# A change to a kernel

A Trainium2 kernel in Tile for eight cores. Each change is traced through the code before it is run; then its result is given, and at the end why.

## The inputs

From the reference program:

~~~python
kernel_name = 'mk_xattn_ffn_d1_seqx_r2_09bacb'
~~~

The reference program's inputs, by name, type and shape, before any split over the cores:

~~~text
x: bfloat16 [2, 2048, 512]
ctx_1024: bfloat16 [2, 128, 512]
L0_xattn_Wq: bfloat16 [512, 512]
L0_xattn_bq: bfloat16 [512]
L0_xattn_Wk: bfloat16 [512, 512]
L0_xattn_bk: bfloat16 [512]
L0_xattn_Wv: bfloat16 [512, 512]
L0_xattn_bv: bfloat16 [512]
L0_xattn_Wo: bfloat16 [512, 512]
L0_xattn_bo: bfloat16 [512]
L0_ffn_router_w: bfloat16 [16, 512]
L0_ffn_correction_bias: bfloat16 [16]
L0_ffn_gate_w: bfloat16 [16, 512, 128]
L0_ffn_up_w: bfloat16 [16, 512, 128]
L0_ffn_down_w: bfloat16 [16, 128, 512]
L0_ffn_shared_gate_w: bfloat16 [1024, 512]
L0_ffn_shared_up_w: bfloat16 [1024, 512]
L0_ffn_shared_down_w: bfloat16 [512, 1024]
~~~

## The kernel

This version passes the check below.

~~~python
import numpy as np
import ml_dtypes
import concourse.bass as bass
from concourse import mybir
from concourse.libnrt import PhysicalAddress
from concourse.replica_groups import get_dma_mask_from_physical, logical_to_physical_core_id
F32 = mybir.dt.float32
BF = mybir.dt.bfloat16
ALU = mybir.AluOpType
ACTF = mybir.ActivationFunctionType
AX = mybir.AxisListType
L = 2048
SCALE = 0.25 / 512.0
EPS = 1e-5
def input_shard_spec():
    return {
        "x": ("core_a", ("core_b", "hbm"), None),
        "ctx_1024": ("core_a", None, None),
    }
def _constants():
    n = np.arange(L)
    h = np.zeros(L)
    odd = n % 2 == 1
    h[odd] = (2.0 / L) / np.tan(np.pi * n[odd] / L)
    q = np.arange(128)
    idx = (128 * np.arange(16)[None, :, None] + q[None, None, :] - q[:, None, None]) % L
    t = -h[idx].astype(np.float32)
    hi = t.astype(ml_dtypes.bfloat16)
    lo = (t - hi.astype(np.float32)).astype(ml_dtypes.bfloat16)
    hilb = np.stack([hi, lo], 1).reshape(128, 2 * 2048)
    sel = np.zeros((2, 80, 3, 48))
    for r in range(8):
        b, qq = divmod(r, 4)
        for m in range(2):
            for c in range(5):
                g = (4 * qq - 1 + m + c) % 16
                for v, i in enumerate((g, 15 - g, (16 - g) % 16)):
                    sel[b, 10 * r + 5 * m + c, v, i] += 1
                    sel[b, 10 * r + 5 * m + c, v, [16 + i, 32 + i]] += 1 - 2 * m
    sel = sel.reshape(2 * 80, 144).astype(np.float32)
    pick = np.zeros((4, 16, 5))
    for qq in range(4):
        for a in range(5):
            pick[qq, (4 * qq - 1 + a) % 16, a] = 1
    pick = pick.reshape(64, 5).astype(ml_dtypes.bfloat16)
    return hilb, sel, pick
def kernel(tc, ins, outs):
    nc = tc.nc
    out = outs[0]
    groups = [list(range(8))]
    hilb_np, sel_np, pick_np = _constants()
    hilb_d = nc.inline_tensor(hilb_np, name="c_hilb")
    sel_d = nc.inline_tensor(sel_np, name="c_sel")
    pick_d = nc.inline_tensor(pick_np, name="c_pick")
    gsk = nc.dram_tensor("gsk", [128 * 770], F32)
    combd = nc.dram_tensor("combd", [16, 512], BF)
    pid_sp = nc.sync.partition_id()
    V, A, P, G, SP = nc.vector, nc.scalar, nc.tensor, nc.gpsimd, nc.sync
    from contextlib import ExitStack
    with ExitStack() as es:
        es.enter_context(tc.manual_schedule())
        wp = es.enter_context(tc.sbuf_pool(name="wp", bufs=1))
        ps = es.enter_context(tc.psum_pool(name="ps", bufs=1))
        natcm = tc.sbuf_pool(name="nat", bufs=1)
        nat = natcm.__enter__()
        EARLY = {"sg_n", "su_n", "sd_n", "hilb", "sk", "wk_t", "wq_t", "wv_t", "wqT", "gsb", "wo_t", "x_t", "xT",
                 "rsb", "nmb", "ahi", "alo", "khi", "klo", "k32", "ctxT", "ctx_t", "prodb", "prod", "lnb", "vocT2", "bo_b", "xcT", "s32", "v32", "vT"}
        def T(shape, dt, name, **kw):
            return (nat if name in EARLY else wp).tile(shape, dt, name=name, **kw)
        def PS(name, dt=F32, cols=512, tag="t"):
            return ps.tile([128, cols], dt, name=name, tag=tag, bufs=4)
        anti = T([128, 128], BF, "anti")
        ident = T([128, 128], BF, "ident")
        ident32 = T([128, 128], F32, "ident32")
        onehot = T([128, 10, 10], F32, "onehot")
        blk = T([16, 16, 16], F32, "blk")
        inv512b = T([128, 128], BF, "inv512b")
        ones32 = T([128, 16], F32, "ones32")
        inv512 = T([128, 1], F32, "inv512")
        epsc = T([128, 1], F32, "epsc")
        warm = T([128, 512], BF, "warm", tag="wv")
        V.memset(warm[:], 0.0)
        V.memset(epsc[:], EPS)
        V.memset(inv512b[:], 1.0 / 512)
        V.memset(inv512[:], 1.0 / 512)
        V.memset(ones32[:], 1.0)
        def pat(t, pattern, base, mult):
            G.memset(t, 0.0)
            G.affine_select(out=t, in_=t, compare_op=ALU.not_equal, fill=1.0, base=base, pattern=pattern,
                            channel_multiplier=mult)
        pat(anti[:], [[1, 128]], -127, 1)
        pat(ident[:], [[-1, 128]], 0, 1)
        pat(ident32[:], [[-1, 128]], 0, 1)
        pat(blk[:], [[-1, 16], [0, 16]], 0, 1)
        G.memset(onehot[:], 0.0)
        for c in range(10):
            G.memset(onehot[:, c, c:c + 1], 1.0)
        gsb = T([128, 768], F32, "gsb")
        G.memset(gsb[:, 0:128], 0.0)
        G.memset(gsb[:, 640:768], 0.0)
        dT = T([10, 256], F32, "dT")
        G.memset(dT[:, 128:129], 0.0)
        A.preload_act_table_set("natural_log_exp_and_others")
        ctx_t = T([128, 512], BF, "ctx_t")
        SP.dma_start(out=ctx_t[:], in_=ins["ctx_1024"][0])
        wk_t = T([128, 4, 512], BF, "wk_t", tag="re")
        SP.dma_start(out=wk_t[:], in_=ins["L0_xattn_Wk"][:, :].rearrange("(p k) n -> p k n", p=128))
        wq_t = T([128, 4, 512], BF, "wq_t")
        SP.dma_start(out=wq_t[:], in_=ins["L0_xattn_Wq"][:, :].rearrange("(p k) n -> p k n", p=128))
        bkv = T([128, 2, 4], BF, "bkv")
        A.dma_start(out=bkv[:, 0, :], in_=ins["L0_xattn_bk"][:].rearrange("(p j) -> p j", j=4))
        x_t = T([128, 4, 512], BF, "x_t")
        SP.dma_start(out=x_t[:], in_=ins["x"][0].rearrange("(i p) c -> p i c", p=128))
        A.dma_start(out=bkv[:, 1, :], in_=ins["L0_xattn_bv"][:].rearrange("(p j) -> p j", j=4))
        bo_c = T([128, 4], BF, "bo_c")
        A.dma_start(out=bo_c[:], in_=ins["L0_xattn_bo"][:].rearrange("(p k) -> p k", k=4))
        rw_n = T([16, 512], BF, "rw_n")
        A.dma_start(out=rw_n[:], in_=ins["L0_ffn_router_w"][:, :])
        wv_t = T([128, 4, 512], BF, "wv_t")
        SP.dma_start(out=wv_t[:], in_=ins["L0_xattn_Wv"][:, :].rearrange("(p k) n -> p k n", p=128))
        bo_b = T([128, 512], BF, "bo_b")
        SP.dma_start(out=bo_b[:], in_=ins["L0_xattn_bo"][:].partition_broadcast(128))
        wo_t = T([128, 4, 512], BF, "wo_t")
        SP.dma_start(out=wo_t[:], in_=ins["L0_xattn_Wo"][:, :].rearrange("(p k) n -> p k n", p=128))
        hilb = T([128, 2, 16, 128], BF, "hilb")
        SP.dma_start(out=hilb[:], in_=hilb_d[:, :].rearrange("p (h d r) -> p h d r", h=2, d=16))
        sel = T([80, 3, 48], F32, "sel")
        SP.dma_start(out=sel[:].rearrange("r v c -> r (v c)"), in_=sel_d[bass.ds(pid_sp // 4 * 80, 80), :])
        pick = T([16, 5], BF, "pick")
        SP.dma_start(out=pick[:], in_=pick_d[bass.ds(pid_sp % 4 * 16, 16), :])
        cb_b = T([128, 16], BF, "cb_b")
        SP.dma_start(out=cb_b[:], in_=ins["L0_ffn_correction_bias"][:].partition_broadcast(128))
        sg_n = T([128, 8, 512], BF, "sg_n")
        su_n = T([128, 8, 512], BF, "su_n")
        sd_n = T([128, 4, 1024], BF, "sd_n")
        sg_v = ins["L0_ffn_shared_gate_w"][:, :].rearrange("(j q) c -> q j c", q=128)
        su_v = ins["L0_ffn_shared_up_w"][:, :].rearrange("(j q) c -> q j c", q=128)
        SP.dma_start(out=sg_n[:, 0:4], in_=sg_v[:, 0:4])
        def rsqrt(dst, var, name, n, scale=1.0):
            ln = T([128, n], F32, name, **({"tag": "rc"} if n == 512 else {}))
            A.activation(ln[:], var, ACTF.Ln, bias=epsc[:], scale=scale)
            A.activation(dst, ln[:], ACTF.Exp, scale=-0.5)
        def cols4(w, k, j):
            return w[:, k, :].rearrange("p (q j) -> p j q", j=4)[:, j, :]
        def csplit(w, k):
            return w.rearrange("t (p k) -> t k p", k=4)[:, k, :]
        pwarm = PS("p_warm", tag="acc")
        for i in range(5):
            P.matmul(pwarm[:], warm[:, 0:128], warm[:], start=True, stop=True)
        p1 = PS("p_ctx", BF, 1024)
        for k in range(4):
            P.transpose(p1[:, 128 * k:128 * k + 128], csplit(ctx_t[:], k), anti[:])
        ctxT = T([128, 4, 128], BF, "ctxT")
        V.tensor_copy(ctxT[:], p1[:, 0:512].rearrange("p (k s) -> p k s", k=4))
        for i in range(4):
            P.matmul(pwarm[:, 0:256], warm[:, 0:128], warm[:, 0:256], start=True, stop=True)
        bkv32 = T([128, 2, 4], F32, "bkv32")
        V.tensor_copy(bkv32[:, 0], bkv[:, 0])
        pk = PS("p_k")
        for j in range(4):
            for k in range(4):
                P.matmul(pk[:, 128 * j:128 * j + 128], cols4(wk_t, k, j), ctxT[:, k, :], start=k == 0, stop=k == 3)
        k32 = T([128, 4, 128], F32, "k32", tag="ra")
        V.tensor_tensor(k32[:], pk[:].rearrange("p (j s) -> p j s", j=4),
                        bkv32[:, 0, :].unsqueeze(2).to_broadcast([128, 4, 128]), ALU.add)
        khi = T([128, 4, 128], BF, "khi")
        A.copy(khi[:], k32[:])
        klo = T([128, 4, 128], BF, "klo")
        V.tensor_tensor(klo[:], k32[:], khi[:], ALU.subtract)
        wqT = T([128, 4, 4, 128], BF, "wqT")
        for h in range(2):
            pw = PS(f"p_wq{h}", BF, 1024)
            for jj in range(2):
                for k in range(4):
                    o = 128 * (4 * jj + k)
                    P.transpose(pw[:, o:o + 128], cols4(wq_t, k, 2 * h + jj), ident[:])
            (A.copy, V.tensor_copy)[h](wqT[:, 2 * h:2 * h + 2], pw[:].rearrange("p (j k c) -> p j k c", j=2, k=4))
        xT = T([128, 4, 512], BF, "xT")
        st1 = T([128, 4, 6], F32, "st1")
        mv1 = T([128, 4, 2], F32, "mv1")
        for i in range(2):
            V.bn_stats(st1[:, i, :], x_t[:, i, :])
        for h in range(2):
            px = PS(f"p_x{h}", BF, 1024, tag="acc")
            for kk in range(2):
                for i in range(4):
                    o = 512 * kk + 128 * i
                    P.transpose(px[:, o:o + 128], csplit(x_t[:, i, :], 2 * h + kk), ident[:])
            A.copy(xT[:, 2 * h:2 * h + 2, :], px[:].rearrange("p (k t) -> p k t", k=2))
        for i in range(2, 4):
            V.bn_stats(st1[:, i, :], x_t[:, i, :])
        for i in range(4):
            V.bn_aggr(mv1[:, i, :], st1[:, i, :])
        nmean = T([128, 4], BF, "nmean")
        V.tensor_scalar(nmean[:], mv1[:, :, 0], -1.0, None, ALU.mult)
        rs1 = T([128, 4], F32, "rs1")
        pa = PS("p_a")
        for k in range(4):
            for j in range(4):
                P.matmul(pa[:, 128 * k:128 * k + 128], wqT[:, j, k, :], khi[:, j, :], start=j == 0, stop=False)
                P.matmul(pa[:, 128 * k:128 * k + 128], wqT[:, j, k, :], klo[:, j, :], start=False, stop=j == 3)
        ahi = T([128, 4, 128], BF, "ahi")
        pav = pa[:].rearrange("p (k s) -> p k s", k=4)
        A.copy(ahi[:], pav)
        rsqrt(rs1[:], mv1[:, :, 1], "rs1l", 4)
        alo = T([128, 4, 128], BF, "alo")
        V.tensor_tensor(alo[:], pav, ahi[:], ALU.subtract)
        rs1h = T([128, 2, 4], BF, "rs1h")
        V.tensor_copy(rs1h[:, 0], rs1[:])
        V.tensor_tensor(rs1h[:, 1], rs1[:], rs1h[:, 0], ALU.subtract)
        asum32 = T([128, 128], F32, "asum32")
        V.tensor_reduce(asum32[:], pa[:].rearrange("p (k s) -> p s k", k=4), AX.X, ALU.add)
        asum = T([128, 128], BF, "asum")
        V.tensor_copy(asum[:], asum32[:])
        pgs = [PS(f"p_g{v}") for v in range(2)]
        halves = [slice(256 * v, 256 * v + 256) for v in range(2)]
        for v in range(2):
            for k in range(4):
                P.matmul(pgs[v][:, 0:256], ahi[:, k, :], xT[:, k, halves[v]], start=k == 0, stop=False)
        pmb = PS("p_mb", tag="acc")
        for i in range(4):
            P.matmul(pmb[:, 128 * i:128 * i + 128], nmean[:, i:i + 1].to_broadcast([128, 128]), ident[:], start=True, stop=True)
        nmb = T([128, 512], BF, "nmb")
        A.copy(nmb[:], pmb[:])
        prs = PS("p_rs", tag="acc")
        for i in range(4):
            for h in range(2):
                P.matmul(prs[:, 128 * i:128 * i + 128], rs1h[:, h, i:i + 1].to_broadcast([128, 128]), ident[:], start=h == 0, stop=h == 1)
        rsb = T([128, 512], F32, "rsb", tag="rc")
        A.copy(rsb[:], prs[:])
        gdst = gsk[0:128 * 768].rearrange("(s f) -> s f", f=768)
        for v in range(2):
            for k in range(4):
                P.matmul(pgs[v][:, 0:256], alo[:, k, :], xT[:, k, halves[v]], start=False, stop=False)
            P.matmul(pgs[v][:, 0:256], asum[:], nmb[:, halves[v]], start=False, stop=True)
            V.tensor_tensor(gsb[:, 128 + 256 * v:384 + 256 * v], pgs[v][:, 0:256], rsb[:, halves[v]], ALU.mult)
            SP.dma_start(out=gdst[:, 384 * v:384 * v + 384], in_=gsb[:, 384 * v:384 * v + 384])
        sk = T([128, 2, 640], F32, "sk")
        SP.dma_start(out=sk[:, 0, :], in_=bass.AP(gsk, 127, [[767, 128], [1, 640]]))
        SP.dma_start(out=sk[:, 1, :], in_=bass.AP(gsk, 1, [[769, 128], [1, 640]]))
        xb = T([128, 4, 512], F32, "xb")
        for i in range(4):
            G.tensor_tensor(xb[:, i, :], x_t[:, i, :], bo_b[:], ALU.add)
        xcT = T([128, 4, 512], BF, "xcT", tag="re")
        for k in range(4):
            G.tensor_tensor(xcT[:, k, :], xT[:, k, :], nmb[:], ALU.add)
        SP.dma_start(out=sg_n[:, 4:8], in_=sg_v[:, 4:8])
        SP.dma_start(out=su_n[:, 0:4], in_=su_v[:, 0:4])
        ga, ua, da = [], [], []
        def load_experts(q, upto):
            es_ = slice(4 * q, 4 * q + 4)
            if len(ga) <= q:
                ga.append(T([128, 4, 4, 128], BF, f"ga{q}"))
                SP.dma_start(out=ga[q][:], in_=ins["L0_ffn_gate_w"][es_].rearrange("e (p k) h -> p e k h", p=128))
                ua.append(T([128, 4, 4, 128], BF, f"ua{q}"))
                SP.dma_start(out=ua[q][:], in_=ins["L0_ffn_up_w"][es_].rearrange("e (p k) h -> p e k h", p=128))
            if upto == 3:
                da.append(T([128, 4, 512], BF, f"da{q}"))
                SP.dma_start(out=da[q][:], in_=ins["L0_ffn_down_w"][es_].rearrange("e h c -> h e c"))
        sgT = T([128, 8, 4, 128], BF, "sgT")
        suT = T([128, 8, 4, 128], BF, "suT")
        sdT = T([128, 8, 512], BF, "sdT")
        def shared_batch(n, ev):
            w, h = divmod(n, 4)
            pp = PS(f"p_s{n}", BF, 1024, tag="acc")
            for jj in range(2):
                for k in range(4):
                    o = 128 * (4 * jj + k)
                    j = 2 * h + jj
                    src = sd_n[:, k, 128 * j:128 * j + 128] if w == 2 else csplit((sg_n, su_n)[w][:, j, :], k)
                    P.transpose(pp[:, o:o + 128], src, ident[:])
            if w == 2:
                ev(sdT[:, 2 * h:2 * h + 2, :], pp[:].rearrange("p (j c) -> p j c", j=2))
            else:
                ev((sgT, suT)[w][:, 2 * h:2 * h + 2], pp[:].rearrange("p (j k c) -> p j k c", j=2, k=4))
        V.tensor_copy(bkv32[:, 1], bkv[:, 1])
        pv = PS("p_v", tag="acc")
        for j in range(4):
            for k in range(4):
                P.matmul(pv[:, 128 * j:128 * j + 128], cols4(wv_t, k, j), ctxT[:, k, :], start=k == 0, stop=k == 3)
        rwc = T([16, 512], F32, "rwc", tag="rd")
        rsum = T([16, 2], F32, "rsum")
        A.activation(rwc[:], rw_n[:], ACTF.Identity, accum_out=rsum[:, 0:1])
        A.mul(rsum[:, 1:2], rsum[:, 0:1], -1.0 / 512)
        A.activation(rwc[:], rw_n[:], ACTF.Identity, bias=rsum[:, 1:2])
        rwh = T([16, 2, 512], BF, "rwh")
        A.copy(rwh[:, 0], rwc[:])
        v32 = T([128, 4, 128], F32, "v32", tag="rb")
        V.tensor_tensor(v32[:], pv[:].rearrange("p (j s) -> p j s", j=4),
                        bkv32[:, 1, :].unsqueeze(2).to_broadcast([128, 4, 128]), ALU.add)
        vT = T([128, 2, 4, 128], BF, "vT")
        V.tensor_copy(vT[:, 0], v32[:])
        V.tensor_tensor(vT[:, 1], v32[:], vT[:, 0], ALU.subtract)
        V.tensor_tensor(rwh[:, 1], rwc[:], rwh[:, 0], ALU.subtract)
        shared_batch(0, A.copy)
        pvo = PS("p_vo", tag="acc")
        for h in range(2):
            for j in range(4):
                P.matmul(pvo[:], vT[:, h, j, :], wo_t[:, j, :], start=h == 0 and j == 0, stop=h == 1 and j == 3)
        prw = PS("p_rw", BF, 1024, tag="acc")
        for h in range(2):
            for k in range(4):
                P.transpose(prw[:, 64 * h + 16 * k:64 * h + 16 * k + 16], csplit(rwh[:, h, :], k), ident[0:16, 0:16])
        rwT = T([128, 2, 4, 16], BF, "rwT")
        A.copy(rwT[:].rearrange("p h k e -> p (h k e)"), prw[:, 0:128])
        vo = T([128, 512], BF, "vo", tag="wv")
        A.copy(vo[:], pvo[:])
        st2 = T([128, 4, 6], F32, "st2")
        mv2 = T([128, 4, 2], F32, "mv2")
        for i in range(4):
            V.bn_stats(st2[:, i, :], xb[:, i, :])
        vst = T([128, 6], F32, "vst")
        vmv = T([128, 2], F32, "vmv")
        V.bn_stats(vst[:], pvo[:])
        V.bn_aggr(vmv[:], vst[:])
        voc = T([128, 512], BF, "voc")
        vocl = T([128, 512], BF, "vocl")
        V.tensor_scalar(voc[:], pvo[:], vmv[:, 0:1], None, ALU.subtract)
        V.scalar_tensor_tensor(vocl[:], pvo[:], vmv[:, 0:1], voc[:], ALU.subtract, ALU.subtract)
        plog = PS("p_log")
        plv = plog[:, 0:64].rearrange("p (i e) -> p i e", i=4)
        for h in range(2):
            for k in range(4):
                P.matmul(plv, bo_c[:, k:k + 1].to_broadcast([128, 128]),
                         rwT[:, h, k, :].unsqueeze(1).to_broadcast([128, 4, 16]), start=h == 0 and k == 0, stop=False)
        for i in range(4):
            for h in range(2):
                for k in range(4):
                    P.matmul(plog[:, 16 * i:16 * i + 16], xT[:, k, 128 * i:128 * i + 128], rwT[:, h, k, :], start=False, stop=False)
        pd = PS("p_d")
        for c in range(10):
            o = 128 * (c % 5)
            P.matmul(pd[0:10, 0:128], onehot[:, c, :], sk[:, c // 5, o:o + 128], start=c == 0, stop=c == 9)
        V.tensor_copy(dT[:, 0:128], pd[0:10, 0:128])
        V.tensor_copy(dT[:, 129:256], pd[0:10, 127:0:-1])
        pvt = PS("p_vt", BF, 1024, tag="acc")
        for h in range(2):
            for k in range(4):
                P.transpose(pvt[:, 512 * h + 128 * k:512 * h + 128 * k + 128], csplit((voc, vocl)[h][:], k), ident[:])
        vocT2 = T([128, 2, 4, 128], BF, "vocT2")
        A.mul(vocT2[:, 0].rearrange("p k s -> p (k s)"), pvt[:, 0:512], 2.0)
        V.tensor_scalar(vocT2[:, 1].rearrange("p k s -> p (k s)"), pvt[:, 512:1024], 2.0, None, ALU.mult)
        pgq = PS("p_gq")
        hl = [(h, g, k) for (h, g) in ((0, 0), (0, 1), (1, 0)) for k in range(4)]
        for k in range(4):
            P.matmul(pgq[:], vocT2[:, 0, k, :], xT[:, k, :], start=k == 0, stop=False)
        def value_products():
            pq = PS("p_q", tag="acc")
            for k in range(4):
                P.matmul(pgq[:], vocT2[:, 1, k, :], xT[:, k, :], start=False, stop=False)
            for n, (h, g, k) in enumerate(hl):
                P.matmul(pq[:, 0:128], vocT2[:, h, k, :], vocT2[:, g, k, :], start=n == 0, stop=n == 11)
            for h in range(2):
                for k in range(4):
                    P.matmul(pq[:, 128:129], vocT2[:, h, k, :], bo_c[:, k:k + 1], start=h == 0 and k == 0, stop=h == 1 and k == 3)
            for n, (h, g, k) in enumerate(hl):
                P.matmul(pq[:, 144:160], vocT2[:, h, k, :], rwT[:, g, k, :], start=n == 0, stop=n == 11)
            return pq
        def value_tail(pq):
            qh = T([128, 2, 128], BF, "qh")
            V.tensor_scalar(qh[:, 0], pq[:, 0:128], 0.25, None, ALU.mult)
            V.scalar_tensor_tensor(qh[:, 1], pq[:, 0:128], 0.25, qh[:, 0], ALU.mult, ALU.subtract)
            vbo2 = T([128, 1], F32, "vbo2")
            V.tensor_copy(vbo2[:], pq[:, 128:129])
            vorw = T([128, 2, 16], BF, "vorw")
            V.tensor_scalar(vorw[:, 0], pq[:, 144:160], 0.5, None, ALU.mult)
            V.scalar_tensor_tensor(vorw[:, 1], pq[:, 144:160], 0.5, vorw[:, 0], ALU.mult, ALU.subtract)
            return qh, vbo2, vorw
        dall = T([80, 256], F32, "dall")
        with tc.collective(replica_groups=groups, shared_outs=[dall[:]], sems=1) as cc:
            (recv,) = cc.sems
            inc = cc.remote_dma_broadcast_einops(dall[:], dT[:], remote_sem=recv, repeat="R p c -> S (R p) c")
            cc.wait_inc(recv, inc, acquire=[dall[:]])
        for i in range(4):
            V.bn_aggr(mv2[:, i, :], st2[:, i, :])
        bst = T([128, 6], F32, "bst")
        bmv = T([128, 2], F32, "bmv")
        V.bn_stats(bst[:], bo_b[:])
        V.bn_aggr(bmv[:], bst[:])
        mv2h = T([128, 2, 4], BF, "mv2h")
        V.tensor_copy(mv2h[:, 0], mv2[:, :, 1])
        V.tensor_tensor(mv2h[:, 1], mv2[:, :, 1], mv2h[:, 0], ALU.subtract)
        boc = T([128, 4], F32, "boc")
        V.tensor_scalar(boc[:], bo_c[:], bmv[:, 0:1], None, ALU.subtract)
        gate = T([1, 4], F32, "gate")
        SP.dma_start(out=gate[:], in_=dall[0:1, 0:4])
        SP.dma_start(out=su_n[:, 4:8], in_=su_v[:, 4:8])
        SP.dma_start(out=sd_n[:], in_=ins["L0_ffn_shared_down_w"][:, :].rearrange("(m p) h -> p m h", p=128))
        load_experts(0, 2)
        shared_batch(1, A.copy)
        shared_batch(2, A.copy)
        zf = T([128, 2, 32], BF, "zf")
        pz, py = PS("p_z"), PS("p_y")
        for (t, c0, c1) in ((pz, 16, 48), (py, 0, 16)):
            for n, (v, lo, wd) in enumerate(((0, 0, 128), (2, 0, 1), (1, 128, 128))):
                P.matmul(t[0:wd, 0:c1 - c0], dall[:, lo:lo + wd], sel[:, v, c0:c1], start=n == 0, stop=n == 2 and t is pz)
        V.tensor_copy(zf[:, 0], pz[:, 0:32])
        V.tensor_tensor(zf[:, 1], pz[:, 0:32], zf[:, 0], ALU.subtract)
        for (hz, hh) in ((0, 0), (0, 1), (1, 0)):
            for d in range(16):
                P.matmul(py[:, 0:16], hilb[:, hh, d, :], zf[:, hz, 16 - d:32 - d], start=False, stop=hz == 1 and d == 15)
        corr = T([128, 16], F32, "corr")
        V.tensor_copy(corr[:], py[:, 0:16])
        pc = PS("p_c")
        pyv = pc[0:16, 0:128]
        P.transpose(pyv, corr[:], ident32[:])
        cT = T([16, 128], F32, "cT")
        NEG = -3.0e38
        cand = T([16, 16], F32, "cand")
        tmp1 = T([16, 128], F32, "tmp1")
        V.max(cand[:, 0:8], pyv)
        V.match_replace(tmp1[:], cand[:, 0:8], pyv, NEG)
        V.max(cand[:, 8:16], tmp1[:])
        cb = T([16, 16, 16], F32, "cb")
        V.tensor_tensor(cb[:], cand[:].unsqueeze(1).to_broadcast([16, 16, 16]), blk[:], ALU.mult)
        shared_batch(3, A.copy)
        A.copy(cT[:], pyv)
        shared_batch(4, A.copy)
        pt = PS("p_t")
        P.matmul(pt[0:16, 0:256], ones32[0:16, 0:16], cb[:].rearrange("p a b -> p (a b)"), start=True, stop=True)
        v16 = T([16, 16], F32, "v16")
        tmp2 = T([16, 256], F32, "tmp2")
        nmx = T([16, 1], F32, "nmx")
        e15 = T([16, 15], F32, "e15")
        den = T([16, 1], F32, "den")
        eall = T([16, 128], F32, "eall")
        rden = T([16, 1], F32, "rden")
        wsel = T([16, 128], F32, "wsel")
        wbf = T([16, 2, 128], BF, "wbf")
        V.max(v16[:, 0:8], pt[0:16, 0:256])
        V.match_replace(tmp2[:], v16[:, 0:8], pt[0:16, 0:256], NEG)
        V.tensor_scalar(nmx[:], v16[:, 0:1], -SCALE, None, ALU.mult)
        V.max(v16[:, 8:16], tmp2[:])
        A.activation(eall[:], cT[:], ACTF.Exp, bias=nmx[:], scale=SCALE)
        A.activation(e15[:], v16[:, 0:15], ACTF.Exp, bias=nmx[:], scale=SCALE, accum_out=den[:])
        V.scalar_tensor_tensor(wsel[:], cT[:], v16[:, 14:15], eall[:], ALU.is_ge, ALU.mult)
        V.reciprocal(rden[:], den[:])
        V.tensor_scalar(wbf[:, 0], wsel[:], rden[:], None, ALU.mult)
        V.scalar_tensor_tensor(wbf[:, 1], wsel[:], rden[:], wbf[:, 0], ALU.mult, ALU.subtract)
        pq = value_products()
        shared_batch(5, A.copy)
        w1 = T([1, 2, 640], BF, "w1")
        for h in range(2):
            pwa, pwb = PS(f"p_wa{h}", tag="t" if h == 0 else "acc"), PS(f"p_wb{h}", tag="t" if h == 0 else "acc")
            for a in range(5):
                dst = pwa[0:1, 128 * a:128 * a + 128] if a < 3 else pwb[0:1, 128 * a - 384:128 * a - 256]
                P.matmul(dst, pick[:, a:a + 1], wbf[:, h], start=True, stop=True)
            V.tensor_copy(w1[:, h, 0:384], pwa[0:1, 0:384])
            A.copy(w1[:, h, 384:640], pwb[0:1, 0:256])
        qh, vbo2, vorw = value_tail(pq)
        sTf = T([128, 2, 512], BF, "sTf")
        sT, sTl = sTf[:, 0], sTf[:, 1]
        w1a = w1[:]
        for h in range(2):
            (SP, A)[h].dma_start(out=sTf[:, h], in_=bass.AP(w1a.tensor, w1a.offset + 640 * h + 1, [[w1a.ap[0][0], 1], [1, 128], [1, 512]]))
        load_experts(0, 3)
        for q in range(1, 4):
            load_experts(q, 3)
        for n in range(6, 12):
            shared_batch(n, A.copy if n % 2 else V.tensor_copy)
        pe2 = PS("p_e2")
        for i in range(4):
            for h in range(2):
                P.matmul(pe2[:, 128 * i:128 * i + 128], mv2h[:, h, i:i + 1].to_broadcast([128, 128]), ident[:], start=i == 0 and h == 0, stop=False)
        px1 = [PS(f"p_x1{k}", tag="acc") for k in range(4)]
        for k in range(2):
            P.matmul(px1[k][:], ident[:], xcT[:, k, :], start=True, stop=False)
        P.matmul(pgq[:], qh[:, 0, :], sT, start=False, stop=False)
        P.matmul(pgq[:], qh[:, 1, :], sT, start=False, stop=False)
        P.matmul(pgq[:], qh[:, 0, :], sTl, start=False, stop=True)
        for k in range(2, 4):
            P.matmul(px1[k][:], ident[:], xcT[:, k, :], start=True, stop=False)
        for k in (3, 0, 1, 2):
            P.matmul(px1[k][:], csplit(voc[:], k), sT, start=False, stop=True)
        prodb = T([128, 512], BF, "prodb")
        prod = T([128, 512], F32, "prod", tag="rb")
        s32 = T([128, 512], F32, "s32", tag="ra")
        G.tensor_tensor(s32[:], sT, sTl, ALU.add)
        V.scalar_tensor_tensor(prodb[:], pgq[:], vbo2[:], sT, ALU.add, ALU.mult)
        V.scalar_tensor_tensor(prod[:], pgq[:], vbo2[:], s32[:], ALU.add, ALU.mult)
        P.matmul(pe2[:], inv512b[:], prodb[:], start=False, stop=True)
        for i in range(4):
            for n, (a, h) in enumerate(((sT, 0), (sT, 1), (sTl, 0))):
                P.matmul(plog[:, 16 * i:16 * i + 16], a[:, 128 * i:128 * i + 128], vorw[:, h, :], start=False, stop=False)
        for i in range(4):
            P.matmul(plog[:, 64 + i:65 + i], prod[:, 128 * i:128 * i + 128], inv512[:], start=False, stop=i == 3)
        x1f = T([128, 512], F32, "x1f", tag="rd")
        A.activation(x1f[:], px1[3][:], ACTF.Identity, bias=boc[:, 3:4])
        pwarm2 = PS("p_warm2", tag="t")
        rstdb = T([128, 512], F32, "rstdb")
        rsqrt(rstdb[:], pe2[:], "lnb", 512)
        vcol = T([128, 4], F32, "vcol")
        V.tensor_tensor(vcol[:], plog[:, 64:68], mv2[:, :, 1], ALU.add)
        xhT = T([128, 4, 512], BF, "xhT")
        for i in range(6):
            P.matmul(pwarm2[:, 0:256], ident[:], xcT[:, 0, 0:256], start=True, stop=True)
        G.tensor_tensor(xhT[:, 3, :], x1f[:], rstdb[:], ALU.mult)
        for k in range(3):
            V.scalar_tensor_tensor(xhT[:, k, :], px1[k][:], boc[:, k:k + 1], rstdb[:], ALU.add, ALU.mult)
        rs2 = T([128, 4], F32, "rs2")
        rsqrt(rs2[:], vcol[:], "rs2l", 4)
        A.preload_act_table_set("silu_and_others")
        route = []
        def R(eng, fn, *a, **kw):
            route.append(lambda: getattr(eng, fn)(*a, **kw))
        lg = T([128, 4, 16], F32, "lg")
        th = T([128, 4, 16], F32, "th")
        sc = T([128, 4, 16], F32, "sc")
        R(V, "tensor_tensor", lg[:], plv, rs2[:].unsqueeze(2).to_broadcast([128, 4, 16]), ALU.mult)
        R(A, "activation", th[:], lg[:], ACTF.Tanh, scale=0.5)
        R(V, "tensor_scalar", sc[:], th[:], 0.5, 0.5, ALU.mult, ALU.add)
        cb32 = T([128, 16], F32, "cb32")
        R(V, "tensor_copy", cb32[:], cb_b[:])
        sb = T([128, 4, 16], F32, "sb")
        R(V, "tensor_tensor", sb[:], sc[:], cb32[:].unsqueeze(1).to_broadcast([128, 4, 16]), ALU.add)
        def second(src, n, name):
            v = src.rearrange("p n (a b) -> p n a b", a=2)
            mx = T([128, n, 2], F32, name + "mx")
            mn = T([128, n, 2], F32, name + "mn")
            R(V, "tensor_tensor", mx[:], v[:, :, :, 0], v[:, :, :, 1], ALU.max)
            R(V, "tensor_tensor", mn[:], v[:, :, :, 0], v[:, :, :, 1], ALU.min)
            t1 = T([128, n], F32, name + "t1")
            a = T([128, n], F32, name + "a")
            b = T([128, n], F32, name + "b")
            R(V, "tensor_tensor", t1[:], mx[:, :, 0], mx[:, :, 1], ALU.max)
            R(V, "tensor_tensor", a[:], mx[:, :, 0], mx[:, :, 1], ALU.min)
            R(V, "tensor_tensor", b[:], mn[:, :, 0], mn[:, :, 1], ALU.max)
            R(V, "tensor_tensor", a[:], a[:], b[:], ALU.max)
            return t1, a
        t1, t2 = second(sb[:].rearrange("p i (g e) -> p (i g) e", g=4), 16, "ra")
        gs = T([128, 16], F32, "gs")
        R(V, "tensor_tensor", gs[:], t1[:], t2[:], ALU.add)
        _, g2 = second(gs[:].rearrange("p (i g) -> p i g", g=4), 4, "rb")
        gm = T([128, 4, 4], F32, "gm")
        R(V, "tensor_tensor", gm[:], gs[:].rearrange("p (i g) -> p i g", g=4), g2[:].unsqueeze(2).to_broadcast([128, 4, 4]), ALU.is_ge)
        R(V, "tensor_scalar", gm[:], gm[:], -1.0, 1.0e30, ALU.add, ALU.mult)
        msk = T([128, 4, 16], F32, "msk")
        R(V, "tensor_tensor", msk[:].rearrange("p i (g e) -> p (i g) e", g=4), sb[:].rearrange("p i (g e) -> p (i g) e", g=4),
          gm[:].rearrange("p i g -> p (i g)").unsqueeze(2).to_broadcast([128, 16, 4]), ALU.add)
        m8 = T([128, 4, 8], F32, "m8")
        for i in range(4):
            R(V, "max", m8[:, i, :], msk[:, i, :])
        wv = T([128, 4, 16], F32, "wv")
        R(V, "tensor_tensor", wv[:], msk[:], m8[:, :, 3:4].to_broadcast([128, 4, 16]), ALU.is_ge)
        R(V, "tensor_tensor", wv[:], wv[:], sc[:], ALU.mult)
        ws = T([128, 4], F32, "ws")
        R(V, "tensor_reduce", ws[:], wv[:], AX.X, ALU.add)
        R(V, "tensor_scalar", ws[:], ws[:], 1e-20, None, ALU.add)
        R(V, "reciprocal", ws[:], ws[:])
        comb = T([128, 4, 16], F32, "comb")
        R(V, "tensor_tensor", comb[:], wv[:], ws[:].unsqueeze(2).to_broadcast([128, 4, 16]), ALU.mult)
        cmT = T([16, 512], BF, "cmT")
        state = {}
        def comb_out():
            pcm = PS("p_cm")
            for i in range(4):
                P.transpose(pcm[0:16, 128 * i:128 * i + 128], comb[:, i, :], ident32[:])
            A.copy(cmT[:], pcm[0:16, :])
            SP.dma_start(out=combd[:, :], in_=cmT[:])
            for q in range(2):
                SP.dma_start(out=cbb[:, 8 * q:8 * q + 8, :], in_=combd[8 * q:8 * q + 8, :].partition_broadcast(128))
        natcm.__exit__(None, None, None)
        lp = es.enter_context(tc.sbuf_pool(name="lp", bufs=1, reuse_waits="tile"))
        hp = es.enter_context(tc.sbuf_pool(name="hp", bufs=3, reuse_waits="tile"))
        cbb = lp.tile([128, 16, 512], BF, name="cbb")
        SPLIT = 12
        GROUPS = ((0, 256), (256, 384), (384, 512))
        work = [(n, 0, 512) for n in range(SPLIT)]
        for (a, b) in GROUPS:
            work += [(n, a, b) for n in range(SPLIT, 24)]
        landed = []
        for (a, b) in GROUPS:
            for (c0, c1) in ((0, 512),) if b < 512 else ((0, 256), (256, 512)):
                landed.append((a, b, c0, c1, lp.tile([128, 7, (b - a) // 128, c1 - c0], BF, name=f"landed{a}_{c0}")))
                G.memset(landed[-1][4][:].rearrange("p r i c -> p (r i c)"), 0.0)
        cc = es.enter_context(tc.collective(replica_groups=groups, shared_outs=[t[4][:] for t in landed], sems=len(landed)))
        acc = [PS(f"acc{i}", tag="acc") for i in range(4)]
        def weights(n):
            if n < 8:
                return sgT[:, n], suT[:, n], sdT[:, n, :]
            e = n - 8
            return ga[e // 4][:, e % 4], ua[e // 4][:, e % 4], da[e // 4][:, e % 4, :]
        def gate_up(idx):
            n, a, b = work[idx]
            w = b - a
            gw, uw, _ = weights(n)
            if w == 512:
                pgt, put = PS(f"pg{idx}"), PS(f"pu{idx}")
                pgt, put = pgt[:], put[:]
            else:
                pgu = PS(f"pgu{idx}")
                pgt, put = pgu[:, 0:w], pgu[:, 256:256 + w]
            order = [(pgt, gw, k) for k in range(4)] + [(put, uw, k) for k in range(4)]
            if idx == 0:
                order = [(t, m, k) for k in range(4) for (t, m) in ((pgt, gw), (put, uw))]
            for (t, m, k) in order:
                P.matmul(t, m[:, k, :], xhT[:, k, a:b], start=k == 0, stop=k == 3)
            sl = hp.tile([128, 512], F32, name="sl")
            A.activation(sl[:, 0:w], pgt, ACTF.Silu)
            hh = hp.tile([128, 512], BF, name="hh", bufs=4)
            if n < 8:
                V.tensor_tensor(hh[:, 0:w], put, sl[:, 0:w], ALU.mult)
            else:
                h0 = hp.tile([128, 512], BF, name="h0")
                V.tensor_tensor(h0[:, 0:w], put, sl[:, 0:w], ALU.mult)
                V.tensor_tensor(hh[:, 0:w], h0[:, 0:w], cbb[:, n - 8, a:b], ALU.mult)
            return hh
        of = out[:, :, :].rearrange("b (q i p) c -> p (b q) i c", i=4, p=128)
        def down(idx, hh):
            n, a, b = work[idx]
            dw = weights(n)[2]
            for i in range(a // 128, b // 128):
                P.matmul(acc[i][:], hh[:, 128 * i - a:128 * i - a + 128], dw, start=n == 0, stop=n == 23)
            if n < 23:
                return
            for g, (a0, _, c0, c1, dst) in enumerate(landed):
                if a0 == a:
                    send(g, a // 128, b // 128, c0, c1, dst)
        def send(g, lo, hi, c0, c1, dst):
            w = c1 - c0
            og = lp.tile([128, hi - lo, w], BF, name=f"og{g}")
            for i in range(lo, hi):
                V.tensor_tensor(og[:, i - lo, :], acc[i][:, c0:c1], xb[:, i, c0:c1], ALU.add)
            for arm in tc.SwitchCoreId([mybir.EngineType.Pool], n=128):
                rank = arm.logical % 8
                phys = [logical_to_physical_core_id(arm.logical - rank + r, arm.node_id_4) % 128 for r in range(8)]
                masks = [get_dma_mask_from_physical(phys[r], phys[0]) for r in range(8)]
                home = PhysicalAddress.from_phys(phys[0], node_id=arm.node_id_4)
                if rank == 0:
                    cc.wait_entry_barrier(synchronizes=[dst[:]])
                    cc.wait_inc(cc.sems[g], sum(bin(m).count("1") for m in masks[1:]), acquire=[dst[:]])
                else:
                    cc.remote_dma(dst[:, rank - 1].rearrange("p i c -> p (i c)"), og[:].rearrange("p i c -> p (i c)"),
                                  remote_sem=cc.sems[g], pid=home.pnc, routing_id=home.rid, dma_engine_mask=masks[rank])
            for i in range(lo, hi):
                SP.dma_start(out=of[:, 0, i, c0:c1], in_=og[:, i - lo, :])
            for i in range(lo, hi):
                SP.dma_start(out=of[:, 1:5, i, c0:c1], in_=dst[:, 0:4, i - lo, :])
                SP.dma_start(out=of[:, 5:8, i, c0:c1], in_=dst[:, 4:7, i - lo, :])
        route[0]()
        pending = [(0, gate_up(0))]
        route[1]()
        ri = 2
        for idx in range(1, len(work)):
            for f in route[ri:ri + 10]:
                f()
            ri += 10
            if idx == 2:
                for i in range(4):
                    P.matmul(acc[i][:], sT[:, 128 * i:128 * i + 128], vo[:], start=False, stop=False)
            if idx == 5:
                comb_out()
            pending.append((idx, gate_up(idx)))
            lag = 1 if work[idx][2] - work[idx][1] == 512 else 2
            while len(pending) > lag:
                down(*pending.pop(0))
        for one in pending:
            down(*one)
~~~

## The check

Each version is built for the chip and then run in the instruction-level simulator with its race detector on. The run must end, and the outputs must be finite and agree with the reference within bounds. A version can fail by a data race, a semaphore race, a deadlock, NaN or inf, wrong values, a read of memory that it has not written, or a refusal by the build. The simulator fills memory that was never written with NaN and refuses most reads of bytes that still belong to an earlier tile. Tile gives a tile its slot at its first write; tiles of one tag take their slots in the order in which the code first writes them, while other ready work may be reordered; a deadlock over slots is found when the kernel is built.

## Change 1, to the kernel above

~~~diff
--- before.py
+++ after.py
@@ -235,6 +235,7 @@
             P.matmul(pgs[v][:, 0:256], asum[:], nmb[:, halves[v]], start=False, stop=True)
             V.tensor_tensor(gsb[:, 128 + 256 * v:384 + 256 * v], pgs[v][:, 0:256], rsb[:, halves[v]], ALU.mult)
             SP.dma_start(out=gdst[:, 384 * v:384 * v + 384], in_=gsb[:, 384 * v:384 * v + 384])
+        SP.dma_start(out=sg_n[:, 4:8], in_=sg_v[:, 4:8])
         sk = T([128, 2, 640], F32, "sk")
         SP.dma_start(out=sk[:, 0, :], in_=bass.AP(gsk, 127, [[767, 128], [1, 640]]))
         SP.dma_start(out=sk[:, 1, :], in_=bass.AP(gsk, 1, [[769, 128], [1, 640]]))
@@ -244,8 +245,8 @@
         xcT = T([128, 4, 512], BF, "xcT", tag="re")
         for k in range(4):
             G.tensor_tensor(xcT[:, k, :], xT[:, k, :], nmb[:], ALU.add)
-        SP.dma_start(out=sg_n[:, 4:8], in_=sg_v[:, 4:8])
         SP.dma_start(out=su_n[:, 0:4], in_=su_v[:, 0:4])
+        SP.dma_start(out=su_n[:, 4:8], in_=su_v[:, 4:8])
         ga, ua, da = [], [], []
         def load_experts(q, upto):
             es_ = slice(4 * q, 4 * q + 4)
@@ -260,9 +261,9 @@
         sgT = T([128, 8, 4, 128], BF, "sgT")
         suT = T([128, 8, 4, 128], BF, "suT")
         sdT = T([128, 8, 512], BF, "sdT")
-        def shared_batch(n, ev):
+        def shared_batch(n, ev, tag="acc"):
             w, h = divmod(n, 4)
-            pp = PS(f"p_s{n}", BF, 1024, tag="acc")
+            pp = PS(f"p_s{n}", BF, 1024, tag=tag)
             for jj in range(2):
                 for k in range(4):
                     o = 128 * (4 * jj + k)
@@ -340,14 +341,15 @@
         vocT2 = T([128, 2, 4, 128], BF, "vocT2")
         A.mul(vocT2[:, 0].rearrange("p k s -> p (k s)"), pvt[:, 0:512], 2.0)
         V.tensor_scalar(vocT2[:, 1].rearrange("p k s -> p (k s)"), pvt[:, 512:1024], 2.0, None, ALU.mult)
+        shared_batch(1, A.copy)
         pgq = PS("p_gq")
         hl = [(h, g, k) for (h, g) in ((0, 0), (0, 1), (1, 0)) for k in range(4)]
         for k in range(4):
             P.matmul(pgq[:], vocT2[:, 0, k, :], xT[:, k, :], start=k == 0, stop=False)
+        for k in range(4):
+            P.matmul(pgq[:], vocT2[:, 1, k, :], xT[:, k, :], start=False, stop=False)
         def value_products():
             pq = PS("p_q", tag="acc")
-            for k in range(4):
-                P.matmul(pgq[:], vocT2[:, 1, k, :], xT[:, k, :], start=False, stop=False)
             for n, (h, g, k) in enumerate(hl):
                 P.matmul(pq[:, 0:128], vocT2[:, h, k, :], vocT2[:, g, k, :], start=n == 0, stop=n == 11)
             for h in range(2):
@@ -384,23 +386,23 @@
         V.tensor_scalar(boc[:], bo_c[:], bmv[:, 0:1], None, ALU.subtract)
         gate = T([1, 4], F32, "gate")
         SP.dma_start(out=gate[:], in_=dall[0:1, 0:4])
-        SP.dma_start(out=su_n[:, 4:8], in_=su_v[:, 4:8])
         SP.dma_start(out=sd_n[:], in_=ins["L0_ffn_shared_down_w"][:, :].rearrange("(m p) h -> p m h", p=128))
         load_experts(0, 2)
-        shared_batch(1, A.copy)
-        shared_batch(2, A.copy)
         zf = T([128, 2, 32], BF, "zf")
         pz, py = PS("p_z"), PS("p_y")
-        for (t, c0, c1) in ((pz, 16, 48), (py, 0, 16)):
+        def sel_sums(t, c0, c1, own):
             for n, (v, lo, wd) in enumerate(((0, 0, 128), (2, 0, 1), (1, 128, 128))):
-                P.matmul(t[0:wd, 0:c1 - c0], dall[:, lo:lo + wd], sel[:, v, c0:c1], start=n == 0, stop=n == 2 and t is pz)
+                P.matmul(t[0:wd, 0:c1 - c0], dall[:, lo:lo + wd], sel[:, v, c0:c1], start=n == 0 and own, stop=n == 2 and own)
+        sel_sums(pz, 16, 48, True)
         V.tensor_copy(zf[:, 0], pz[:, 0:32])
         V.tensor_tensor(zf[:, 1], pz[:, 0:32], zf[:, 0], ALU.subtract)
-        for (hz, hh) in ((0, 0), (0, 1), (1, 0)):
-            for d in range(16):
-                P.matmul(py[:, 0:16], hilb[:, hh, d, :], zf[:, hz, 16 - d:32 - d], start=False, stop=hz == 1 and d == 15)
+        for d in range(16):
+            P.matmul(py[:, 0:32].rearrange("p (h i) -> p h i", h=2), hilb[:, 0, d, :], zf[:, :, 16 - d:32 - d], start=d == 0, stop=False)
+        sel_sums(py, 0, 16, False)
+        for d in range(16):
+            P.matmul(py[:, 0:16], hilb[:, 1, d, :], zf[:, 0, 16 - d:32 - d], start=False, stop=d == 15)
         corr = T([128, 16], F32, "corr")
-        V.tensor_copy(corr[:], py[:, 0:16])
+        V.tensor_reduce(corr[:], py[:, 0:32].rearrange("p (h i) -> p i h", h=2), AX.X, ALU.add)
         pc = PS("p_c")
         pyv = pc[0:16, 0:128]
         P.transpose(pyv, corr[:], ident32[:])
@@ -413,9 +415,10 @@
         V.max(cand[:, 8:16], tmp1[:])
         cb = T([16, 16, 16], F32, "cb")
         V.tensor_tensor(cb[:], cand[:].unsqueeze(1).to_broadcast([16, 16, 16]), blk[:], ALU.mult)
+        shared_batch(2, A.copy)
+        A.copy(cT[:], pyv)
         shared_batch(3, A.copy)
-        A.copy(cT[:], pyv)
-        shared_batch(4, A.copy)
+        shared_batch(4, V.tensor_copy)
         pt = PS("p_t")
         P.matmul(pt[0:16, 0:256], ones32[0:16, 0:16], cb[:].rearrange("p a b -> p (a b)"), start=True, stop=True)
         v16 = T([16, 16], F32, "v16")
@@ -427,6 +430,8 @@
         rden = T([16, 1], F32, "rden")
         wsel = T([16, 128], F32, "wsel")
         wbf = T([16, 2, 128], BF, "wbf")
+        shared_batch(5, A.copy)
+        pq = value_products()
         V.max(v16[:, 0:8], pt[0:16, 0:256])
         V.match_replace(tmp2[:], v16[:, 0:8], pt[0:16, 0:256], NEG)
         V.tensor_scalar(nmx[:], v16[:, 0:1], -SCALE, None, ALU.mult)
@@ -437,8 +442,6 @@
         V.reciprocal(rden[:], den[:])
         V.tensor_scalar(wbf[:, 0], wsel[:], rden[:], None, ALU.mult)
         V.scalar_tensor_tensor(wbf[:, 1], wsel[:], rden[:], wbf[:, 0], ALU.mult, ALU.subtract)
-        pq = value_products()
-        shared_batch(5, A.copy)
         w1 = T([1, 2, 640], BF, "w1")
         for h in range(2):
             pwa, pwb = PS(f"p_wa{h}", tag="t" if h == 0 else "acc"), PS(f"p_wb{h}", tag="t" if h == 0 else "acc")
@@ -447,59 +450,66 @@
                 P.matmul(dst, pick[:, a:a + 1], wbf[:, h], start=True, stop=True)
             V.tensor_copy(w1[:, h, 0:384], pwa[0:1, 0:384])
             A.copy(w1[:, h, 384:640], pwb[0:1, 0:256])
-        qh, vbo2, vorw = value_tail(pq)
         sTf = T([128, 2, 512], BF, "sTf")
         sT, sTl = sTf[:, 0], sTf[:, 1]
         w1a = w1[:]
         for h in range(2):
             (SP, A)[h].dma_start(out=sTf[:, h], in_=bass.AP(w1a.tensor, w1a.offset + 640 * h + 1, [[w1a.ap[0][0], 1], [1, 128], [1, 512]]))
+        qh, vbo2, vorw = value_tail(pq)
         load_experts(0, 3)
         for q in range(1, 4):
             load_experts(q, 3)
-        for n in range(6, 12):
-            shared_batch(n, A.copy if n % 2 else V.tensor_copy)
+        for n in range(6, 11):
+            shared_batch(n, V.tensor_copy if n % 2 else A.copy)
         pe2 = PS("p_e2")
         for i in range(4):
             for h in range(2):
                 P.matmul(pe2[:, 128 * i:128 * i + 128], mv2h[:, h, i:i + 1].to_broadcast([128, 128]), ident[:], start=i == 0 and h == 0, stop=False)
-        px1 = [PS(f"p_x1{k}", tag="acc") for k in range(4)]
-        for k in range(2):
-            P.matmul(px1[k][:], ident[:], xcT[:, k, :], start=True, stop=False)
         P.matmul(pgq[:], qh[:, 0, :], sT, start=False, stop=False)
         P.matmul(pgq[:], qh[:, 1, :], sT, start=False, stop=False)
         P.matmul(pgq[:], qh[:, 0, :], sTl, start=False, stop=True)
-        for k in range(2, 4):
+        px1 = [None] * 4
+        def x1_mm(k):
+            px1[k] = PS(f"p_x1{k}", tag="acc")
             P.matmul(px1[k][:], ident[:], xcT[:, k, :], start=True, stop=False)
-        for k in (3, 0, 1, 2):
             P.matmul(px1[k][:], csplit(voc[:], k), sT, start=False, stop=True)
+        x1_mm(3)
         prodb = T([128, 512], BF, "prodb")
         prod = T([128, 512], F32, "prod", tag="rb")
         s32 = T([128, 512], F32, "s32", tag="ra")
+        x1f = T([128, 512], F32, "x1f", tag="rd")
+        V.scalar_tensor_tensor(prodb[:], pgq[:], vbo2[:], sT, ALU.add, ALU.mult)
         G.tensor_tensor(s32[:], sT, sTl, ALU.add)
-        V.scalar_tensor_tensor(prodb[:], pgq[:], vbo2[:], sT, ALU.add, ALU.mult)
+        A.activation(x1f[:], px1[3][:], ACTF.Identity, bias=boc[:, 3:4])
+        shared_batch(11, A.copy, "t")
+        P.matmul(pe2[:], inv512b[:], prodb[:], start=False, stop=True)
+        for k in range(3):
+            x1_mm(k)
+        rstdb = T([128, 512], F32, "rstdb")
+        rsqrt(rstdb[:], pe2[:], "lnb", 512)
+        A.preload_act_table_set("silu_and_others")
         V.scalar_tensor_tensor(prod[:], pgq[:], vbo2[:], s32[:], ALU.add, ALU.mult)
-        P.matmul(pe2[:], inv512b[:], prodb[:], start=False, stop=True)
+        prodh = T([128, 2, 512], BF, "prodh")
+        V.tensor_copy(prodh[:, 0], prod[:])
         for i in range(4):
             for n, (a, h) in enumerate(((sT, 0), (sT, 1), (sTl, 0))):
                 P.matmul(plog[:, 16 * i:16 * i + 16], a[:, 128 * i:128 * i + 128], vorw[:, h, :], start=False, stop=False)
-        for i in range(4):
-            P.matmul(plog[:, 64 + i:65 + i], prod[:, 128 * i:128 * i + 128], inv512[:], start=False, stop=i == 3)
-        x1f = T([128, 512], F32, "x1f", tag="rd")
-        A.activation(x1f[:], px1[3][:], ACTF.Identity, bias=boc[:, 3:4])
-        pwarm2 = PS("p_warm2", tag="t")
-        rstdb = T([128, 512], F32, "rstdb")
-        rsqrt(rstdb[:], pe2[:], "lnb", 512)
-        vcol = T([128, 4], F32, "vcol")
-        V.tensor_tensor(vcol[:], plog[:, 64:68], mv2[:, :, 1], ALU.add)
         xhT = T([128, 4, 512], BF, "xhT")
-        for i in range(6):
-            P.matmul(pwarm2[:, 0:256], ident[:], xcT[:, 0, 0:256], start=True, stop=True)
         G.tensor_tensor(xhT[:, 3, :], x1f[:], rstdb[:], ALU.mult)
         for k in range(3):
             V.scalar_tensor_tensor(xhT[:, k, :], px1[k][:], boc[:, k:k + 1], rstdb[:], ALU.add, ALU.mult)
+        G.tensor_tensor(prodh[:, 1], prod[:], prodh[:, 0], ALU.subtract)
+        vcol = T([128, 4], F32, "vcol")
         rs2 = T([128, 4], F32, "rs2")
-        rsqrt(rs2[:], vcol[:], "rs2l", 4)
-        A.preload_act_table_set("silu_and_others")
+        mhalf = T([128, 4], F32, "mhalf")
+        G.memset(mhalf[:], -0.5)
+        def token_scale():
+            for i in range(4):
+                for h in range(2):
+                    P.matmul(plog[:, 64 + i:65 + i], prodh[:, h, 128 * i:128 * i + 128], inv512b[:, 0:1], start=False, stop=i == 3 and h == 1)
+            V.tensor_tensor(vcol[:], plog[:, 64:68], mv2[:, :, 1], ALU.add)
+            V.tensor_scalar(vcol[:], vcol[:], EPS, None, ALU.add)
+            G.tensor_tensor(rs2[:], vcol[:], mhalf[:], ALU.pow)
         route = []
         def R(eng, fn, *a, **kw):
             route.append(lambda: getattr(eng, fn)(*a, **kw))
@@ -568,12 +578,11 @@
         work = [(n, 0, 512) for n in range(SPLIT)]
         for (a, b) in GROUPS:
             work += [(n, a, b) for n in range(SPLIT, 24)]
-        landed = []
-        for (a, b) in GROUPS:
-            for (c0, c1) in ((0, 512),) if b < 512 else ((0, 256), (256, 512)):
-                landed.append((a, b, c0, c1, lp.tile([128, 7, (b - a) // 128, c1 - c0], BF, name=f"landed{a}_{c0}")))
-                G.memset(landed[-1][4][:].rearrange("p r i c -> p (r i c)"), 0.0)
-        cc = es.enter_context(tc.collective(replica_groups=groups, shared_outs=[t[4][:] for t in landed], sems=len(landed)))
+        PIECES = [(0, 256, 0, 512), (256, 384, 0, 512), (384, 512, 0, 256), (384, 512, 256, 512)]
+        landed = [lp.tile([128, 7, (b - a) // 128, c1 - c0], BF, name=f"landed{a}_{c0}") for (a, b, c0, c1) in PIECES]
+        def memsets():
+            for t in landed:
+                G.memset(t[:].rearrange("p r i c -> p (r i c)"), 0.0)
         acc = [PS(f"acc{i}", tag="acc") for i in range(4)]
         def weights(n):
             if n < 8:
@@ -597,7 +606,10 @@
                 P.matmul(t, m[:, k, :], xhT[:, k, a:b], start=k == 0, stop=k == 3)
             sl = hp.tile([128, 512], F32, name="sl")
             A.activation(sl[:, 0:w], pgt, ACTF.Silu)
-            hh = hp.tile([128, 512], BF, name="hh", bufs=4)
+            if a == 384:
+                hh = hp.tile([128, 128], BF, name="hq", bufs=24 - SPLIT)
+            else:
+                hh = hp.tile([128, 512], BF, name="hh", bufs=4)
             if n < 8:
                 V.tensor_tensor(hh[:, 0:w], put, sl[:, 0:w], ALU.mult)
             else:
@@ -609,18 +621,31 @@
         def down(idx, hh):
             n, a, b = work[idx]
             dw = weights(n)[2]
+            if a == 384:
+                late.append((hh, dw))
+                P.matmul(accl[0][:, 0:256], hh[:, 0:128], dw[:, 0:256], start=n == SPLIT, stop=n == 23)
+                if n == 23:
+                    send(2, [accl[0][:, 0:256]])
+                    for m, (h, d) in enumerate(late):
+                        P.matmul(accl[1][:, 0:256], h[:, 0:128], d[:, 256:512], start=m == 0, stop=m == len(late) - 1)
+                    send(3, [accl[1][:, 0:256]])
+                return
             for i in range(a // 128, b // 128):
-                P.matmul(acc[i][:], hh[:, 128 * i - a:128 * i - a + 128], dw, start=n == 0, stop=n == 23)
-            if n < 23:
-                return
-            for g, (a0, _, c0, c1, dst) in enumerate(landed):
-                if a0 == a:
-                    send(g, a // 128, b // 128, c0, c1, dst)
-        def send(g, lo, hi, c0, c1, dst):
-            w = c1 - c0
-            og = lp.tile([128, hi - lo, w], BF, name=f"og{g}")
+                P.matmul(acc[i][:], hh[:, 128 * i - a:128 * i - a + 128], dw, start=n == 0, stop=n == 23 or (i == 3 and n == SPLIT - 1))
+            if n == SPLIT - 1:
+                V.tensor_tensor(xb[:, 3, :], acc[3][:], xb[:, 3, :], ALU.add)
+                accl.append(PS("accl0", tag="acc"))
+            if n == 23:
+                send(0 if a == 0 else 1, [acc[i][:] for i in range(a // 128, b // 128)])
+                if a == 256:
+                    accl.append(PS("accl1", tag="acc"))
+        late, accl = [], []
+        def send(g, src):
+            a, b, c0, c1 = PIECES[g]
+            lo, hi, dst = a // 128, b // 128, landed[g]
+            og = lp.tile([128, hi - lo, c1 - c0], BF, name=f"og{g}")
             for i in range(lo, hi):
-                V.tensor_tensor(og[:, i - lo, :], acc[i][:, c0:c1], xb[:, i, c0:c1], ALU.add)
+                V.tensor_tensor(og[:, i - lo, :], src[i - lo], xb[:, i, c0:c1], ALU.add)
             for arm in tc.SwitchCoreId([mybir.EngineType.Pool], n=128):
                 rank = arm.logical % 8
                 phys = [logical_to_physical_core_id(arm.logical - rank + r, arm.node_id_4) % 128 for r in range(8)]
@@ -635,20 +660,20 @@
             for i in range(lo, hi):
                 SP.dma_start(out=of[:, 0, i, c0:c1], in_=og[:, i - lo, :])
             for i in range(lo, hi):
-                SP.dma_start(out=of[:, 1:5, i, c0:c1], in_=dst[:, 0:4, i - lo, :])
-                SP.dma_start(out=of[:, 5:8, i, c0:c1], in_=dst[:, 4:7, i - lo, :])
-        route[0]()
+                SP.dma_start(out=of[:, 1:8, i, c0:c1], in_=dst[:, :, i - lo, :])
         pending = [(0, gate_up(0))]
-        route[1]()
-        ri = 2
+        token_scale()
+        memsets()
+        cc = es.enter_context(tc.collective(replica_groups=groups, shared_outs=[t[:] for t in landed], sems=len(landed)))
+        ri = 0
         for idx in range(1, len(work)):
-            for f in route[ri:ri + 10]:
+            for f in route[ri:ri + 10] if idx > 1 else ():
                 f()
-            ri += 10
+                ri += 1
             if idx == 2:
                 for i in range(4):
                     P.matmul(acc[i][:], sT[:, 128 * i:128 * i + 128], vo[:], start=False, stop=False)
-            if idx == 5:
+            if idx == 6:
                 comb_out()
             pending.append((idx, gate_up(idx)))
             lag = 1 if work[idx][2] - work[idx][1] == 512 else 2
~~~

### Trace

1. Hunks in order.
- Loads: `sg_n[:, 4:8]` moves ahead of the `sk` loads, and `su_n[:, 4:8]` moves ahead of `gate`.
- `shared_batch` gains `tag`. Batch 1 moves before `p_gq`, batches 2 to 5 move around the `cand` and `v16` code, the engines for 6 to 10 swap, and batch 11 goes to tag "t".
- The low-half `pgq` products leave `value_products`, which itself moves earlier; `value_tail` follows the `sTf` DMAs.
- `py` becomes 32 columns wide, and `corr` becomes a reduce.
- `px1` is written in the order 3, 0, 1, 2; `p_warm2` goes.
- New `prodh` and `mhalf`; `rs2` comes from `token_scale` with `ALU.pow` on G.
- `memsets` and the collective move after `gate_up(0)`.
- New `hq`, `accl` and `late`; `xb[:, 3]` absorbs `acc[3]`; the output DMA takes 7 ranks at once; `route` starts at idx 2.

2. Does `py` still hold the same sum? d=0 with `start` writes columns 0:32: `hilb` hi × `zf` hi into 0:16 and hi × `zf` lo into 16:32. The slice 16-d:32-d is 16:32 at d=0, 9:25 at d=7 and 1:17 at d=15, all inside 32. `sel_sums(py, 0, 16, False)` adds with start False onto bits set by d=0 in all four quadrants. Then lo × hi adds into 0:16, the last with stop. `"p (h i) -> p i h"` summed over h gives the three former products plus the sel sums. The single `start` clears the bank once, first, which is what the Trainium skill's PSUM page asks. `pz` keeps its flags.

3. Tag "t" has 4 banks. `p_log` and `p_gq` stay alive; `p_z`, `p_y`, `p_c`, `p_t`, `p_wa0` and `p_wb0` pass through the other two. Then come `p_e2` and `p_s11`, making four live. Can `p_s11` start? It needs the bank of `p_wa0` or `p_wb0`, freed by the w1 copies, which are issued earlier. `pg0` and `pu0` need two of `p_s11` (A.copy), `p_gq` (read by `prod`) and `p_e2` (read by Ln); all three reads precede them. `p_log` now lives until route[0] at idx 2. At idx 1, `pg1` takes the fourth bank and `pu1` waits for `pg0`, released by Silu 0 on A, which waits for nothing later. That closes it.

4. Tag "acc": `p_vt`, `p_s1` to `p_s5`, `p_q`, `p_wa1`, `p_wb1`, `p_s6` to `p_s10`, `px1` 3, 0, 1, 2, then `acc0` to `acc3`. Could the batch 4 copy on V deadlock with `pt`? P issues batches 2, 3, 4, `pt`, 5, `p_q`. V issues `cb`, the copy of 4, then the max over `pt`. `pt` needs only `cb`; the copy needs only batch 4. There is no cycle. `p_q` is held until `value_tail`, which sits after the w1 copies on V; `p_wa1` and `p_wb1` take other banks. `px1` 0 to 2 wait for copies of batches 8 to 10, all issued earlier.

5. Operands of `token_scale`: `prodh` and `inv512b[:, 0:1]` are both bf16, so the matmul is uniform, and hi plus lo keeps about 16 bits. `prodh[:, 0]` is written by V and `prodh[:, 1]` by G from SBUF, before use. Columns 64 to 67 of `p_log` had their bits cleared by the bank's first `start`; h=0 overwrites and h=1 adds. The V add has one PSUM input. `vcol + EPS` to the power -0.5 equals the former Exp(-0.5·Ln(var+eps)). G reads only SBUF. Whether pow is accepted on that engine, the Trainium skill does not say; no printed line opposes it.

6. The table switch: `preload_act_table_set("silu_and_others")` follows the last Ln and Exp (`rstdb`), and `rs2` no longer uses A. Later A work is Copy, Silu and Tanh. Nothing is left in the old set.

7. Route order: idx 2 runs 0–9, idx 3 runs 10–19, idx 4 runs 20–29 and idx 5 runs 30 (`comb`). `comb_out` at idx 6 follows. `cbb` is first read at n=8. The tile `wv` shares its tag with `vo`, whose last read is at idx 2; `wv` is first written as route[25], at idx 4. `for f in route[ri:ri + 10]` fixes the slice before `ri += 1`. All in order.

8. Accumulators. Work is 12 full items, then 12 each for 0:256, 256:384 and 384:512. `acc[3]` starts at n=0, takes the `vo` product at idx 2 and stops at n=11; then `xb[:, 3]` gets it. The third group writes `accl[0]` from n=12 with start, after that V read frees the bank. n=23 calls `send(2, ...)`, adding `xb[:, 3, 0:256]`. Is anything lost for columns 256:512? `late` holds 12 `hq` tiles and their weights, replayed into `accl[1]` with start at m=0 and stop at m=11. `hq` has `24 - SPLIT` = 12 buffers, so no tile is reused and no slot wait arises. `accl1` takes a bank freed by `send(0)` or `send(1)`, and it is appended before any n=23 of the last group because `pending` is FIFO.

9. Collective: `memsets()` writes all four landed tiles before `tc.collective(...)` lists them. `send` reads `cc` when called, first long after idx 0, so it gets the new one. Rank 0's waits keep `cc.sems[g]` with g 0 to 3 matching `PIECES`. On the Pool queue, `rs2` is ahead of the memsets and the sends come last, so a blocked wait does not hold routing. The exit order (collective, `hp`, `lp`) is unchanged. Output `of[:, 1:8, i, c0:c1]` and `dst[:, :, i - lo, :]` are both [128, 7, w].

10. Space, with small tiles rounded to 32 bytes. wp before: 117,472 bytes. `prodh` adds 2,048 and `mhalf` 32; `rs2l` (32) goes, giving about 119,520. nat: four 8 KiB tiles 32,768, `sk` 5,120, four 4 KiB tags 16,384, `gsb` 3,072, `wo_t`, `x_t` and `xT` 12,288, the rest 19,456: 89,088. The sum is 208,608 against about 208 KiB, leaving about 4,200. lp and hp replace nat with 16,384 + 28,672 + 4,096 + 16,384 = 65,536, below 89,088. It fits.

11. Moved loads: batch 1 reads `sg_n[:, 2:4]`, loaded at the start; 2 and 3 read 4:8, loaded before `sk`; 6 and 7 read `su_n[:, 4:8]`, whose load is issued earlier than before. `gate` still holds `sd_n` back. Each read has its writer ahead of it.

12. Weighing: no fault was found. The riskiest new access is the reuse of the `acc[3]` bank by `accl0`, closed by `V.tensor_tensor(xb[:, 3, :], acc[3][:], ...)` issued before `accl0` is first written. What remains is the legality of pow on G and the narrow space margin. A pass is forecast.

Verdict before the run: it passes the check (chance of passing: 80 in 100).

### Result

The version passed the check.

## Why change 1 passed

A near version failed with a data race:

~~~text
concourse.bass_interp.WorkerRaceCondition: Worker process crashed during simulation: 1 (exit code 1)
Worker 1 raised bass_rust.RaceCondition: Multi-core race on landed0_0_934: prior op issued by core 0, current op issued by core 2 (detected on core 0)
WRITE(landed0_0_934) without proper synchronization with prior op WRITE(landed0_0_934) which is core 0 Pool instruction #41, but this WRITE is only synchronized with core 0 Pool instructions through #36.
Prior Instruction I-969 :  PL Memset wait:S[DMAHOSTGEN2_88]>=16 out=[dt.bfloat16@landed0_0_934_set:[[7168, 128], [1, 7168]]] mode=Const constant=0  update:S[Pool_88]++1 layer=timed_kernel
[cut]
~~~

From that version to this one:

~~~diff
--- before.py
+++ after.py
@@ -584,5 +584,4 @@
             for t in landed:
                 G.memset(t[:].rearrange("p r i c -> p (r i c)"), 0.0)
-        cc = es.enter_context(tc.collective(replica_groups=groups, shared_outs=[t[:] for t in landed], sems=len(landed)))
         acc = [PS(f"acc{i}", tag="acc") for i in range(4)]
         def weights(n):
@@ -666,4 +665,5 @@
         token_scale()
         memsets()
+        cc = es.enter_context(tc.collective(replica_groups=groups, shared_outs=[t[:] for t in landed], sems=len(landed)))
         ri = 0
         for idx in range(1, len(work)):
~~~

The easiest place to break was the position of `cc = es.enter_context(tc.collective(...))`. Its `shared_outs=[t[:] for t in landed]` offers the landed tiles to the other cores, which write `dst[:, rank - 1]` on rank 0. `memsets()` fills those same tiles on Pool.

In the near version the collective was entered before `acc = [PS(...)]`, while `memsets()` ran later, after `token_scale()`. The message shows a Memset of `landed0_0_934`, 7168 elements per partition (7 x 2 x 512, the first of `PIECES`), as core 0 Pool instruction #41. Core 2's write was ordered only with core 0's Pool work through #36. Likely that write is rank 2's `cc.remote_dma` into `dst[:, 1]`; the message names the core and buffer, not the line. The zero fill could thus overwrite data already received.

In this version the same line stands just after `memsets()`, so what the collective tells the peers follows the fills. The kernel before the change was protected the same way: its `G.memset(landed[-1][4]...)` loop stood directly above `tc.collective(...)`.

The rule, taken from the message and the two-line difference: where the peers wait for nothing of the owner's but the collective's entry before they write, the owner's initialising writes must precede that entry. How the near version behaves on a chip is not run.

The trace in hindsight. The pass was forecast. Step 9 decided it: "`memsets()` writes all four landed tiles before `tc.collective(...)` lists them" is the order that matters. It did not say that a later fill would race with the peers' writes, and step 12 named the `acc[3]` to `accl0` bank reuse as riskiest instead. The recount of step 10 gives 117,472, 119,520, 89,088 and 208,608 bytes with about 4,200 left, and 65,536 for lp and hp; step 7's 31 route entries also hold. The result settles two open doubts for the build and simulator: the build accepts `ALU.pow` on G, and the space fits. Step 5 rested on an unprinted rule for pow; the chip is not run.

To carry over. When a collective or the fills of its `shared_outs` tiles are moved, check that every local write that initialises those tiles is still issued ahead of the collective's entry, where the peers' writes wait for nothing of the owner's but that entry.
